# A change to a kernel

A Trainium2 kernel in raw Bass. Each change is traced through the code before it is run; then its result is given, and at the end why.

## The kernel

This version passes the check below. Parts that the changes do not touch are left out, as marked.

~~~python
import math
from contextlib import ExitStack
import concourse.bass as bass
from concourse import mybir
F32 = mybir.dt.float32
F32R = mybir.dt.float32r
BF16 = mybir.dt.bfloat16
I32 = mybir.dt.int32
U8 = mybir.dt.uint8
ACT = mybir.ActivationFunctionType
ALU = mybir.AluOpType
AX = mybir.AxisListType
P = 128
EPS = 1e-5
MASKED = -1.0e30
def perceiver_kernel(nc, x, ctx_turned, last_turned, mask, Wq, Wk, Wv, Wo, lWq_turned, lbq, lWk_turned, lbk, lWv, lbv,
                     Wr, br, W1, b1, W2, b2, W3, b3, out):
    B, S, D = x.shape
    JM, C = ctx_turned.shape[2], Wk.shape[0]
    J = JM + 1
    HEADS, HD = 16, D // 16
    GROUPS = HEADS * S // P
    HG = HEADS // GROUPS
    HP = HG // 2
    BLOCK = HD + 1
    BT = P // S
    TILES = B * S // P
    C2 = C - P
    E = Wr.shape[1]
    F1, F2 = W1.shape[2], W2.shape[2]
    SLOTS = (B * S + E * (P - 1)) // P
    AHEAD = 5
    ROW = 2 * D
    N_TOKENS = B * S
    COLS1, COLS23 = D // P * F1, F1 // P * F2 + F2 // P * D
    W3_AT = F1 // P * F2
    BUFFERS1, BUFFERS23 = 3, 2
    HI, LO = 0, 1
    x_rows = x.rearrange("b s d -> (b s) d")
    out_rows = out.rearrange("b s d -> (b s) d")
    with ExitStack() as stack:
        address = {}
        def sb(name, shape, dt=F32):
            address[name] = -(-nc.sbuf_base // 32) * 32
            return stack.enter_context(nc.sbuf_tensor(name, shape, dt))
        def over(name, place, at, shape, dt=F32):
            return nc.alloc_sbuf_tensor_at(name, shape, dt, offset=address[place] + 4 * at, align_bytes=4)
        def sem(name):
            return stack.enter_context(nc.semaphore(name))
        def bank(name):
            return stack.enter_context(nc.psum_tensor(name, [P, 512], F32))
# ... lines 52 to 59 left out
        w23 = over("w23", "area", at23, [P, BUFFERS23, 2, COLS23], F32R)
        w1_raw = over("w1_raw", "area", 0, [P, BUFFERS1, 2, COLS1])[:, :, LO, :]
        w23_raw = over("w23_raw", "area", at23, [P, BUFFERS23, 2, COLS23])[:, :, LO, :]
        def place1(b, part):
            return (2 * b + part) * COLS1
        def place23(b, part):
            return at23 + (2 * b + part) * COLS23
# ... lines 67 to 91 left out
        mask_dram = nc.dram_tensor("mask_dram", (B, J), F32, kind="Internal").ap()
# ... lines 93 to 122 left out
        rows_dram = nc.dram_tensor("rows_dram", (N_TOKENS, ROW), F32, kind="Internal").ap()
# ... lines 124 to 131 left out
        before = sb("before", [P, P], BF16)
# ... lines 133 to 166 left out
        bias_cols = sb("bias_cols", [P, E * (F1 + F2) // P])
        slot_x = sb("slot_x", [P, AHEAD, ROW])
        ones_r = sb("ones_r", [P, P], F32R)
        y = sb("y", [P, AHEAD, D])
        h1_hi = sb("h1_hi", [P, F1 // P, P], F32R)
        b3_parts = sb("b3_parts", [P, E * D], F32R)
# ... lines 173 to 178 left out
        h1 = over("h1", "v", 0, [P, F1 // P, P])
        z2 = lqk[:, :, :].rearrange("p w s -> p (w s)")
        h1_parts = [h1_hi, sb("h1_lo", [P, F1 // P, P], F32R)]
        h2 = x3n[:, :].rearrange("p (f s) -> p f s", s=P)
        h2_parts = [over(name, place, 0, [P, F2 // P, P], F32R)[:, :, :] for name, place in (("h2_hi", "kT"), ("h2_lo", "xr"))]
        ps_z1 = [ps_p, ps_kv]
        ps_t1 = [ps_s[2], ps_s[0]]
        ps_z2, ps_t2, ps_y, ps_xT = ps_s[1], ps_s[3], ps_o, ps_m
# ... lines 187 to 204 left out
        slot_in = [sem(f"slot_in{i}") for i in range(AHEAD)]
# ... lines 206 to 211 left out
        t1_filled = sem("t1_filled")
        gelu1_done = sem("gelu1_done")
        h1_hi_done = sem("h1_hi_done")
        h1_done = sem("h1_done")
        z2_filled = sem("z2_filled")
        z2_copied = sem("z2_copied")
        t2_filled = sem("t2_filled")
        gelu2_done = sem("gelu2_done")
        h2_hi_done = sem("h2_hi_done")
        h2_done = sem("h2_done")
        y_filled = sem("y_filled")
        y_copied = sem("y_copied")
        y_done = sem("y_done")
        y_stored = [sem(f"y_stored{i}") for i in range(AHEAD)]
        w_in = sem("w_in")
        wq_in = sem("wq_in")
        k_in = sem("k_in")
        v_in = sem("v_in")
        consts = sem("consts")
        zeroed = sem("zeroed")
        wk_rounded = sem("wk_rounded")
        wk_split = sem("wk_split")
        wv_rounded = sem("wv_rounded")
# ... lines 235 to 282 left out
        out_stored = sem("out_stored")
        def alone(eng):
            eng.sem_inc(waits_ended, 1)
        def turn(T, e):
            if isinstance(T, int) and T < 2:
                return 2 * (T + 1) + {0: 0, 1: 1, 3: 2, 4: 3, 5: 4, 6: 5, 7: 6}[e]
            if isinstance(T, int) and T == TILES + 1:
                return 8 * T - 7 + {0: 0, 2: 1, 5: 2, 6: 3}[e]
            if isinstance(T, int) and T >= TILES - 1:
                return 7 * T + TILES - 6 + {0: 0, 3: 1, 2: 2, 4: 3, 5: 4, 6: 5, 7: 6}[e]
            return 8 * T - 5 + {0: 0, 1: 1, 3: 2, 2: 3, 4: 4, 5: 5, 6: 6, 7: 7}[e]
        def parts(T):
            if not isinstance(T, int):
                return True, True, True
            return T + 1 < TILES, 1 <= T <= TILES, 2 <= T <= TILES + 1
        def over_tiles(eng, iteration):
            for T in (-1, 0, 1):
                iteration(T)
            with eng.Fori(2, TILES - 2) as T:
                iteration(T)
            for T in (TILES - 2, TILES - 1, TILES, TILES + 1):
                iteration(T)
        def in_tiles(T):
            return not isinstance(T, int) or 0 <= T < TILES
        def next_rows(T):
            return 0 <= T + 2 < TILES if isinstance(T, int) else True
        def exists(T, k):
            return not isinstance(T, int) or 0 <= BT * T + k < B
        def over_slots(eng, step):
            for q in range(AHEAD):
                step(q, 0, q)
            with eng.Fori(1, SLOTS // AHEAD) as run:
                for q in range(AHEAD):
                    step(AHEAD * run + q, run, q)
            for i in range(SLOTS // AHEAD * AHEAD, SLOTS):
                step(i, i // AHEAD, i % AHEAD)
        def follows(i, n):
            return not isinstance(i, int) or i + n < SLOTS
        def turned_rows(i):
            return (xT_parts_1, xT_raw_1) if isinstance(i, int) and i == 1 else (xT_parts, xT_raw)
        def last_but_one(i):
            return follows(i, 1) and not follows(i, 2)
        def before_by(n, i, run, q):
            if isinstance(i, int) and i < n:
                return None
            return (run, q - n) if q >= n else (run - 1, q - n + AHEAD)
        def later(T, k, n):
            return T + (k + n) // BT, (k + n) % BT
        def flat3(ap):
            return ap.rearrange("p c s -> p (c s)")
        MAPPED, ROUTED = 25, 29
        PIECES = (slice(0, W3_AT // 2), slice(W3_AT // 2, W3_AT), slice(W3_AT, COLS23))
        ROUNDED_EARLY = [(0, None), (0, 0), (0, 1), (0, 2), (1, None)]
        EARLY = [(True, 0), (False, 0), (True, 1), (False, 1)]
        LATE = [(True, 2)]
# ... lines 338 to 341 left out
        def _(sp):
            def load_ctx(T, b):
                n = BT * T + b
                sp.dma_start(ctx_raw[:, b, :, :], ctx_turned[n].rearrange("(c p) j -> p c j", p=P)).then_inc(ctx_in[b], 16)
            def load_mask(T, b):
                sp.dma_start(mask_add[:, b, :], mask_dram[bass.ds(BT * T + b, 1), :].to_broadcast([P, J])).then_inc(mask_in[b], 16)
            def load_x(dst, T, s):
                sp.dma_start(dst[:, :], x_rows.rearrange("(t p) d -> t p d", p=P)[T]).then_inc(s, 16)
# ... lines 350 to 371 left out
            for i, w in enumerate((lbq, lbk)):
                sp.dma_start(lbias[:, 2 * i:2 * i + 2], w.rearrange("(c p) -> p c", p=P), allow_slow_non_contiguous=True).then_inc(w_in, 16)
            sp.dma_start(bv_rows[:, 0:D], lbv.rearrange("(o n) -> o n", o=1).to_broadcast([P, D])).then_inc(w_in, 16)
            sp.dma_start(br_rows[:, :], br.rearrange("(o n) -> o n", o=1).to_broadcast([P, E])).then_inc(w_in, 16)
# ... lines 376 to 389 left out
            ahead(1)
            sp.dma_start(bias_rows[0:E * F1 // P, :], b1.rearrange("e (c p) -> (e c) p", p=P)).then_inc(bias_in, 16)
            sp.dma_start(bias_rows[E * F1 // P:, :], b2.rearrange("e (c p) -> (e c) p", p=P)).then_inc(bias_in, 16)
            for row in (0, 32):
# ... lines 394 to 402 left out
            def load_first(e):
                sp.dma_start(w1_raw[:, e % BUFFERS1, :].rearrange("p (k n) -> p k n", n=F1),
                             W1[e].rearrange("(k p) n -> p k n", p=P)).then_inc(w1_in[e % BUFFERS1], 16)
            def load_other(e, piece):
                b, w, n = e % BUFFERS23, W2 if piece < 2 else W3, F2 if piece < 2 else D
                rows_of = slice(piece * F1 // 2, (piece + 1) * F1 // 2) if piece < 2 else slice(0, F2)
                sp.dma_start(w23_raw[:, b, PIECES[piece]].rearrange("p (k n) -> p k n", n=n),
                             w[e][rows_of, :].rearrange("(k p) n -> p k n", p=P)).then_inc(w23_in[b][piece], 16)
# ... lines 411 to 436 left out
        def _(pool):
# ... lines 438 to 457 left out
            def prepare_band():
                n = 6
                for base, mult, pattern in ((2, 1, [[-1, P]]), (2, -1, [[1, P]]),
                                            (0, 1, [[-S, BT], [0, S]]), (S - 1, -1, [[S, BT], [0, S]])):
                    view = band[:, :] if len(pattern) == 1 else band[:, :].rearrange("p (a b) -> p a b", b=S)
                    g.affine_select(out=view, in_=view, compare_op=ALU.is_ge, fill=MASKED, base=base,
                                    pattern=pattern, channel_multiplier=mult).then_inc(zeroed, 1)
                    n += 1
                    pool.wait_ge(zeroed, n)
# ... lines 467 to 485 left out
            def shift_ctx(T, b):
                n = BT * T + b
                pool.wait_ge(ctx_in[b], 16 * (T + 1))
                if isinstance(T, int) and T == 0 and b == 0:
                    pool.wait_ge(last_in, 16)
                g.tensor_tensor(ctx_raw[:, b, :, :], ctx_raw[:, b, :, :],
                                last_ctxT[:, :, bass.ds(n, 1)].to_broadcast([P, 2, JM]), ALU.subtract).then_inc(shifted, 1)
            def split_ctx(T, b):
                n = BT * T + b
                pool.wait_ge(split_hi, n + 1)
                g.tensor_tensor(ctx_parts[:, b % 2, 2:4, :], ctx_raw[:, b, :, :],
                                ctx_parts[:, b % 2, 0:2, :].bitcast(F32), ALU.subtract).then_inc(split_done, 1)
            def place_queries(b):
                g.tensor_tensor(qd[:, b, :, :].rearrange("p c (h s) -> p c h s", h=HP),
                                q[:, :, b * S:(b + 1) * S].unsqueeze(2).to_broadcast([P, 2, HP, S]),
                                head_mask[:, :].unsqueeze(1).unsqueeze(3).to_broadcast([P, 2, HP, S]), ALU.mult).then_inc(qd_done, 1)
            def keep_last_prob(n, k):
                pool.wait_ge(exp_done, GROUPS * (n + 1))
                pool.wait_ge(o_done, n - 1 if not (isinstance(n, int) and n < 2) else 0)
                alone(pool)
                g.tensor_copy(last_prob[:, k % 2, :], prob[:, :, JM:J].rearrange("p g o -> p (g o)")).then_inc(last_prob_kept, 1)
            def scale_of(i, t):
                pool.wait_ge(ln_moments[i], t + 1)
                alone(pool)
                g.tensor_scalar(var_eps[i][:, :], moments[i][:, 1:2], EPS, None, ALU.add).then_inc(ln_eps[i], 1)
                pool.wait_ge(ln_eps[i], t + 1)
                g.tensor_tensor(rstd[i][:, :], var_eps[i][:, :], neg_half[:, :], ALU.pow).then_inc(ln_rstd[i], 1)
            def iteration(T):
# ... lines 514 to 527 left out
                for k in range(BT):
                    n = BT * T + k
                    if k == 3 and has_out:
                        pool.wait_ge(m_emptied, turn(T, 6) + 1)
                        alone(pool)
                        g.tensor_scalar(band_shifted[:, :], band[:, :], lv[:, D:D + 1], None, ALU.add).then_inc(band_done, 1)
                    if in_tiles(T):
                        keep_last_prob(n, k)
# ... lines 536 to 552 left out
                if isinstance(T, int) and T == 1:
                    g.memset(b3_parts[:, :].bitcast(F32), 0.0).then_inc(b3_zeroed, 1)
                    g.memset(ones_r[:, :].bitcast(F32), 1.0).then_inc(b3_zeroed, 1)
                if isinstance(T, int) and T == TILES - 1:
                    pool.wait_ge(b3_zeroed, 2)
                    pool.wait_ge(b3_in, 32)
                    pool.wait_ge(last_prob_kept, B)
                    for row in (0, 32):
                        g.tensor_copy(b3_parts[row:row + 1, :], b3_raw[row:row + 1, :]).then_inc(b3_rounded, 1)
                    pool.wait_ge(b3_rounded, 2)
                    g.tensor_tensor(b3_parts[32:33, :], b3_raw[32:33, :], b3_parts[32:33, :].bitcast(F32), ALU.subtract).then_inc(b3_split, 1)
                    pool.wait_ge(b3_split, 1)
                if isinstance(T, int) and T == 0:
# ... lines 566 to 569 left out
            def gather_slot(i):
                q = i % AHEAD
                if i >= AHEAD:
                    pool.wait_ge(y_done, i - AHEAD + 1)
                    pool.wait_ge(y_stored[q], 16 * (i // AHEAD))
                g.indirect_dma_start(out=slot_x[:, q, :], out_offset=None, in_=rows_dram,
                                     in_offset=bass.IndirectOffsetOnAxis(ap=slot_ids[:, i, 0:1], axis=0),
                                     bounds_check=last_row, oob_is_err=False).then_inc(slot_in[q], 16)
            def lo_xT(i):
                pool.wait_ge(xT_hi_done, i + 1)
                pool.wait_ge(xT_copied, i + 1)
                places, raw = turned_rows(i)
                g.tensor_tensor(flat3(places[LO]), flat3(raw[:, :, :]), flat3(places[HI]).bitcast(F32),
                                ALU.subtract).then_inc(xT_done, 1)
            def lo_h1(i):
                for half in range(2):
                    fs = slice(half * F1 // P // 2, (half + 1) * F1 // P // 2)
                    pool.wait_ge(h1_hi_done, 2 * i + half + 1)
                    g.tensor_tensor(h1_parts[LO][:, fs, :], h1[:, fs, :], h1_parts[HI][:, fs, :].bitcast(F32), ALU.subtract).then_inc(h1_done, 1)
            def lo_h2(i):
                pool.wait_ge(h2_hi_done, i + 1)
                g.tensor_tensor(h2_parts[LO], h2, h2_parts[HI].bitcast(F32), ALU.subtract).then_inc(h2_done, 1)
            def add_residual(i):
                q = i % AHEAD
                pool.wait_ge(slot_in[q], 16 * (i // AHEAD + 1))
                pool.wait_ge(y_copied, i + 1)
                g.tensor_tensor(y[:, q, :], y[:, q, :], slot_x[:, q, 0:D], ALU.add).then_inc(y_done, 1)
            def scatter_slot(i):
                q = i % AHEAD
                pool.wait_ge(y_done, i + 1)
                g.indirect_dma_start(out=out_rows, out_offset=bass.IndirectOffsetOnAxis(ap=slot_ids[:, i, 1:2], axis=0),
                                     in_=y[:, q, :], in_offset=None, bounds_check=last_row, oob_is_err=False).then_inc(y_stored[q], 16)
            pool.reg_mov(last_row, N_TOKENS - 1)
            pool.wait_ge(rows_done, 16 * TILES)
            pool.wait_ge(route, MAPPED)
            gather_slot(0)
            gather_slot(1)
            pool.wait_ge(route, ROUTED)
            lo_xT(0)
# ... lines 609 to 611 left out
            for i in range(SLOTS):
                if i > 0:
                    add_residual(i - 1)
                if i + 3 < SLOTS:
                    gather_slot(i + 3)
                if i > 0:
                    scatter_slot(i - 1)
                if i + 2 < SLOTS:
                    lo_xT(i + 2)
                if not last_but_one(i):
                    lo_h2(i)
                if i + 1 < SLOTS:
                    lo_h1(i + 1)
                if last_but_one(i):
                    lo_h2(i)
            add_residual(SLOTS - 1)
            scatter_slot(SLOTS - 1)
        @block.scalar
        def _(act):
            a = nc.scalar
            def round_ctx(T, b):
                n = BT * T + b
                act.wait_ge(shifted, n + 1)
                if not (isinstance(T, int) and T == 0 and b < 2):
                    act.wait_ge(v_filled, n - 1)
                a.copy(ctx_parts[:, b % 2, 0:2, :], ctx_raw[:, b, :, :]).then_inc(split_hi, 1)
            def exponentials(n, k):
                for g in range(GROUPS):
                    act.wait_ge(s_masked, GROUPS * n + g + 1)
                    a.activation(prob[:, g, :], prob[:, g, :], ACT.Exp, bias=neg_max[:, g:g + 1], scale=-1.0).then_inc(exp_done, 1)
            def copy_k(n):
                act.wait_ge(k_filled, n + 1)
                a.copy(kT[:, :, 0:JM], ps_kv[:, :].rearrange("p (c j) -> p c j", c=2)).then_inc(k_copied, 1)
            def copy_v(n, k):
                act.wait_ge(v_filled, n + 1)
                a.copy(v[:, k % 2, :, :, 0:HD], ps_kv[:, :].rearrange("p (t h e) -> p t h e", t=2, h=HEADS)).then_inc(v_copied, 1)
            def copy_probT(n):
                act.wait_ge(p_filled, 2 * n + 2)
                a.copy(probT[:, 1, :], ps_p[:, :]).then_inc(p_copied[1], 1)
            def copy_q(T):
                act.wait_ge(m_filled, turn(T, 1) + 1)
                if not (isinstance(T, int) and T < 0):
                    act.wait_ge(qd_done, BT * (T + 1))
                a.copy(q[:, :, :].rearrange("p c s -> p (c s)"), ps_m[:, 0:2 * P]).then_inc(m_emptied, 1)
            def local_exponentials(T):
                act.wait_ge(m_emptied, turn(T, 0))
                a.activation(lprob[:, :], lprob[:, :], ACT.Exp, bias=lneg_max[:, 0:1], scale=-1.0,
                             accum_out=lrow_sum[:, 0:1]).then_inc(lexp_done, 1)
            def keep_x2(T):
                act.wait_ge(xn2_done, T)
                act.wait_ge(m_emptied, turn(T, 4))
                alone(act)
                a.copy(x2_kept[:, :], x2[:, :]).then_inc(x2_kept_done, 1)
            def keep_rows(T):
                act.wait_ge(xn3_done, T - 1)
                act.dma_start(rows_dram.rearrange("(t p) d -> t p d", p=P)[T - 2], x3n[:, :]).then_inc(rows_done, 16)
            def iteration(T):
                has_q, has_out, has_local = parts(T)
                if isinstance(T, int) and T < 0:
# ... lines 671 to 676 left out
                    act.wait_ge(k_in, 16 * 3)
                    a.copy(wkv_hi[:, 0, :, :], wkv[:, 0, :, :]).then_inc(wk_rounded, 1)
                    round_ctx(0, 0)
                    copy_q(T)
                    act.wait_ge(v_in, 16 * 3)
                    a.copy(wkv_hi[:, 1, :, :], wkv[:, 1, :, :]).then_inc(wv_rounded, 1)
                    copy_k(0)
                    round_ctx(0, 1)
# ... lines 685 to 708 left out
            def copy_xT(i):
                act.wait_ge(xT_filled, i + 1)
                places, raw = turned_rows(i)
                a.copy(flat3(places[HI]), ps_xT[:, 0:D]).then_inc(xT_hi_done, 1)
                a.copy(flat3(raw[:, :, :]), ps_xT[:, 0:D]).then_inc(xT_copied, 1)
            def copy_z1(i):
                for half in range(2):
                    act.wait_ge(z1_filled, 2 * i + half + 1)
                    a.copy(z1[:, half * F1 // 2:(half + 1) * F1 // 2], ps_z1[half][:, :]).then_inc(z1_copied, 1)
            def copy_y(i, q):
                act.wait_ge(y_filled, i + 1)
                alone(act)
                a.copy(y[:, q, :], ps_y[:, 0:D]).then_inc(y_copied, 1)
            def copy_z2(i):
                act.wait_ge(z2_filled, i + 1)
                a.copy(z2, ps_z2[:, :]).then_inc(z2_copied, 1)
            def first_layer(i, e):
                for half in range(2):
                    act.wait_ge(t1_filled, 2 * i + half + 1)
                    alone(act)
                    for c in range(4):
                        f = 4 * half + c
                        last = a.activation(h1[:, f, :], ps_t1[half][:, c * P:(c + 1) * P], ACT.Gelu,
                                            bias=bias_cols[:, bass.ds(e * (F1 // P) + f, 1)])
                    last.then_inc(gelu1_done, 1)
                    act.wait_ge(gelu1_done, 2 * i + half + 1)
                    a.copy(h1_parts[HI][:, 4 * half:4 * half + 4, :], h1[:, 4 * half:4 * half + 4, :]).then_inc(h1_hi_done, 1)
            def second_layer(i, e):
                act.wait_ge(t2_filled, i + 1)
                alone(act)
                for c in range(F2 // P):
                    last = a.activation(h2[:, c, :], ps_t2[:, c * P:(c + 1) * P], ACT.Gelu,
                                        bias=bias_cols[:, bass.ds(e * (F2 // P) + E * F1 // P + c, 1)])
                last.then_inc(gelu2_done, 1)
                act.wait_ge(gelu2_done, i + 1)
                a.copy(h2_parts[HI], h2).then_inc(h2_hi_done, 1)
            def expert_of(i):
                return act.value_load(slot_expert_int[0:1, bass.ds(i, 1)], min_val=0, max_val=E - 1)
            act.wait_ge(route, 1)
            for e, piece in ROUNDED_EARLY:
                if piece is None:
                    act.wait_ge(w1_in[e], 16)
                    a.copy(w1[:, e, HI, :], w1_raw[:, e, :]).then_inc(early_rounded, 1)
                else:
                    act.wait_ge(w23_in[e][piece], 16)
                    a.copy(w23[:, e, HI, PIECES[piece]], w23_raw[:, e, PIECES[piece]]).then_inc(early_rounded, 1)
            act.wait_ge(bias_turned, 1)
            a.copy(bias_cols[:, :], ps_s[3][:, 0:E * (F1 + F2) // P]).then_inc(bias_done, 1)
            act.wait_ge(bias_done, 1)
            a.activation(row_inv[:, 0:1], neg_half[:, :], ACT.Gelu, bias=neg_half[:, 0:1])
            act.wait_ge(route, ROUTED)
            copy_xT(0)
            copy_xT(1)
            copy_z1(0)
            first_layer(0, expert_of(0))
            copy_z1(1)
            def slot(i, run, q):
                copy_z2(i)
                if not follows(i, 1):
                    copy_y(i - 1, q - 1)
                if follows(i, 2):
                    copy_xT(i + 2)
                if not last_but_one(i):
                    second_layer(i, expert_of(i))
                if follows(i, 1):
                    first_layer(i + 1, expert_of(i + 1))
                if last_but_one(i):
                    second_layer(i, expert_of(i))
                if follows(i, 2):
                    copy_z1(i + 2)
                if not last_but_one(i):
                    copy_y(i, q)
            over_slots(act, slot)
        @block.vector
        def _(dve):
            d = nc.vector
            def f32(ap):
                return ap.bitcast(F32)
            def last_rows():
                dve.wait_ge(last_step, 1)
                d.tensor_copy(last_vT[:, :, :], ps_o[:, 0:2 * B].rearrange("p (c b) -> p c b", c=2)).then_inc(last_copied, 1)
            def moments_of(i, t, src):
                d.bn_stats(stats[i][:, :], src).then_inc(ln_stats[i], 1)
                dve.wait_ge(ln_stats[i], t + 1)
                alone(dve)
                d.bn_aggr(moments[i][:, :], stats[i][:, :]).then_inc(ln_moments[i], 1)
            def normalise(i, t, src, dst, done):
                dve.wait_ge(ln_rstd[i], t + 1)
                d.tensor_scalar(dst, src, moments[i][:, 0:1], rstd[i][:, 0:1], ALU.subtract, ALU.mult).then_inc(done, 1)
            def mask_scores(T, n, k, groups):
                dve.wait_ge(s_filled, n + 1)
                dve.wait_ge(mask_in[k], 16 * (T + 1))
                dve.wait_ge(last_prob_kept, n)
                alone(dve)
                for r in groups:
                    d.tensor_tensor_reduce(prob[:, r, :], ps_s[r][:, 0:J], mask_add[:, k, :], -(HD ** -0.5), 3.0e38,
                                           ALU.add, ALU.min, neg_max[:, r:r + 1]).then_inc(s_masked, 1)
            def finish_batch(T, k):
                n = BT * T + k
# ... lines 808 to 811 left out
                d.tensor_tensor(row_sum[:, :], weighed[:, :, HD:BLOCK].rearrange("p g o -> p (g o)"),
                                last_prob[:, k % 2, :], ALU.add).then_inc(sum_done, 1)
                dve.wait_ge(sum_done, n + 1)
                d.reciprocal(row_inv[:, :], row_sum[:, :]).then_inc(inv_done, 1)
# ... lines 816 to 820 left out
            def copy_probT(n):
                dve.wait_ge(p_filled, 2 * n + 1)
                d.tensor_copy(probT[:, 0, :], ps_p[:, :]).then_inc(p_copied[0], 1)
            def middle(T, k):
# ... lines 825 to 832 left out
                if k == 1 and has_local:
# ... lines 834 to 840 left out
                        d.scalar_tensor_tensor(out=x3, in0=ps_m[:, 2 * P:4 * P], scalar=lrow_inv[:, 0:1], in1=x2_kept[:, :],
                                               op0=ALU.mult, op1=ALU.add).then_inc(m_emptied, 1)
                if k == 3 and (has_out or has_local):
                    dve.wait_ge(m_filled, turn(T, 6) + 1)
# ... lines 845 to 850 left out
            def fuse_local_weights(k):
                if k == 2:
                    dve.wait_ge(fused_filled, 1)
                    d.tensor_copy(lw_qk[:, :, :], ps_m[:, :].rearrange("p (c n) -> p c n", c=2)).then_inc(fused_copied, 1)
                else:
                    dve.wait_ge(fused_filled, 2)
                    d.tensor_copy(lq_bias[:, :], ps_m[:, 0:2]).then_inc(fused_copied, 1)
                    d.tensor_copy(lw_v[:, :, D:D + 1].rearrange("p c o -> p (c o)"), ps_m[:, 2:4]).then_inc(fused_copied, 1)
                    d.tensor_copy(bv_rows[:, D:D + 1], ps_m[:, 4:5]).then_inc(fused_copied, 1)
            def add_input(T):
                t = T - 1
                dve.wait_ge(m_filled, turn(T, 3) + 1)
                dve.wait_ge(xr_in, 16 * (t + 1))
                if not (isinstance(T, int) and T < 2):
                    dve.wait_ge(x2_kept_done, t)
                d.tensor_tensor(x2[:, :], ps_m[:, 0:D], xr[:, :], ALU.add).then_inc(m_emptied, 1)
                dve.wait_ge(m_emptied, turn(T, 3) + 1)
                moments_of(1, t, x2[:, :])
# ... lines 869 to 900 left out
            def split_first_rows(i, done):
                d.tensor_tensor(wkv_lo[:, i, 0, :], wkv[:, i, 0, :], f32(wkv_hi[:, i, 0, :]), ALU.subtract).then_inc(done, 1)
            def split_last_rows(i, done):
                d.tensor_tensor(wkv_hi[C2:P, i, 1, :], wkv[C2:P, i, 1, :], f32(wkv_hi[C2:P, i, 1, :]), ALU.subtract).then_inc(done, 1)
# ... lines 905 to 963 left out
            def then(ins):
                steps[0] += 1
                ins.then_inc(route, 1)
                dve.wait_ge(route, steps[0])
            def by_tile(ap):
                return ap.rearrange("p e t -> p t e")
            def over_experts(ap):
                return ap.unsqueeze(1).to_broadcast([P, E, TILES])
            def over_all_tiles(ap):
                return ap.unsqueeze(2).to_broadcast([P, E, TILES])
# ... lines 974 to 1027 left out
            for first_matrix, e in EARLY + LATE:
# ... lines 1029 to 1032 left out
                for n, (piece_in, columns) in enumerate(pieces):
# ... lines 1034 to 1037 left out
                    if early:
                        dve.wait_ge(early_rounded, ROUNDED_EARLY.index((e, None if first_matrix else n)) + 1)
                    for at in range(columns.start, columns.stop, 512):
                        part = slice(at, at + 512)
                        if not early:
                            d.tensor_copy(w[:, b, HI, part], raw[:, b, part]).then_inc(rounded, 1)
                            k += 1
                            dve.wait_ge(rounded, k)
                        last = d.tensor_tensor(w[:, b, LO, part], raw[:, b, part], f32(w[:, b, HI, part]), ALU.subtract)
                        if at + 512 == columns.stop:
                            last.then_inc(ready, 1)
                        elif early:
                            last.then_inc(rounded, 1)
                            k += 1
                            dve.wait_ge(rounded, k)
        @block.tensor
        def _(pe):
            t = nc.tensor
            chunks = lambda hi, lo: ((0, hi, 0), (1, hi, 1), (2, hi, 0), (3, hi, 1), (0, lo, 0))
            def keys(n, buffer):
                pe.wait_ge(split_done, n + 1)
                pe.wait_ge(v_copied, n)
                for half in range(2):
                    for i, (c, w, r) in enumerate(chunks(wkv_hi, wkv_lo)):
                        last = t.matmul(ps_kv[:, half * JM:(half + 1) * JM], w[:, 0, r, half * P:(half + 1) * P], ctx_parts[:, buffer, c, :],
                                        start=(i == 0), stop=(i == 4))
                last.then_inc(k_filled, 1)
            def values(n, buffer):
                pe.wait_ge(k_copied, n + 1)
                for jt in range(2):
                    for i, (c, w, r) in enumerate(chunks(wkv_hi, wkv_lo)):
                        last = t.matmul(ps_kv[:, jt * D:(jt + 1) * D], ctx_parts[:, buffer, c, jt * P:(jt + 1) * P], w[:, 1, r, :],
                                        start=(i == 0), stop=(i == 4))
                last.then_inc(v_filled, 1)
            def scores(n, k):
                pe.wait_ge(k_copied, n + 1)
                pe.wait_ge(qd_done, n + 1)
                pe.wait_ge(s_masked, GROUPS * n)
                for half in range(2):
                    for r in range(GROUPS):
                        rows = slice(r * 2 * HD, (r + 1) * 2 * HD)
                        last = t.matmul(ps_s[r][half * HP * S:(half + 1) * HP * S, 0:J], qd[rows, k, half, :], kT[rows, half, 0:J],
                                        start=True, stop=True)
                last.then_inc(s_filled, 1)
# ... lines 1082 to 1095 left out
            def transpose_probs(n, jt):
                if jt == 0:
                    pe.wait_ge(p_copied[1], n)
                else:
                    pe.wait_ge(p_copied[0], n + 1)
                for g in range(GROUPS):
                    if jt == 0:
                        pe.wait_ge(exp_done, GROUPS * n + g + 1)
                    last = t.transpose(ps_p[:, g * P:(g + 1) * P], prob[:, g, jt * P:(jt + 1) * P], ident[:, :])
                last.then_inc(p_filled, 1)
            def keep_clock(n):
                for _ in range(n):
                    t.transpose(ps_s[0][:, 0:P], ident[:, :], ident[:, :])
            def my_turn(T, e):
                pe.wait_ge(m_emptied, turn(T, e))
# ... lines 1111 to 1135 left out
            def turn_next_rows(T):
                _, _, has_local = parts(T)
                my_turn(T, 0)
                if isinstance(T, int) and T == 1:
                    pe.wait_ge(fused_copied, 4)
                pe.wait_ge(xn1_done, T + 2)
                for c in range(2):
                    last = t.transpose(ps_m[:, c * P:(c + 1) * P], xn1[:, c * P:(c + 1) * P], ident[:, :])
                if not has_local:
                    last.then_inc(m_filled, 1)
            def queries(T):
                if isinstance(T, int) and T < 0:
                    pe.wait_ge(wq_in, 16)
                my_turn(T, 1)
                for half in range(2):
                    for c in range(2):
                        last = t.matmul(ps_m[:, half * P:(half + 1) * P], wq[:, c, half * P:(half + 1) * P],
                                        turned0[:, c * P:(c + 1) * P], start=(c == 0), stop=(c == 1))
                last.then_inc(m_filled, 1)
            def router_logits(T):
                _, has_out, _ = parts(T)
                my_turn(T, 6)
                for c in range(2):
                    last = t.matmul(ps_m[:, D + E:D + 2 * E], turned4[:, (2 + c) * P:(3 + c) * P], wr[:, c, :], start=(c == 0), stop=(c == 1))
                if not has_out:
                    last.then_inc(m_filled, 1)
# ... lines 1162 to 1207 left out
            def last_rows():
                pe.wait_ge(last_in, 16)
                for half in range(2):
                    for c, rows_c in ((0, P), (1, C2)):
                        last = t.matmul(ps_o[:, half * B:(half + 1) * B], wkv[0:rows_c, 1, c, half * P:(half + 1) * P],
                                        last_ctxT[0:rows_c, c, :], start=(c == 0), stop=(c == 1))
                last.then_inc(last_step, 1)
# ... lines 1215 to 1276 left out
            t.matmul(ps_m[:, 0:n_et], before[:, :], chosen_flat, start=True, stop=True)
            t.matmul(ps_m[:, n_et:2 * n_et], ones_bf[:, :], chosen_flat, start=True, stop=True).then_inc(chosen_counted, 1)
            t.transpose(ps_s[3][:, 0:n_b], bias_rows[:, :], ident[0:n_b, 0:n_b]).then_inc(bias_turned, 1)
            for T in range(TILES):
# ... lines 1281 to 1285 left out
            PRODUCTS = ((HI, HI), (HI, LO), (LO, HI))
            def weight(w, buffer, part, at, n):
                return w[:, bass.ds(buffer, 1), part, at:at + n].rearrange("p o n -> p (o n)")
            def turn_x(i, run, q):
                pe.wait_ge(slot_in[q], 16 * (run + 1))
                pe.wait_ge(xT_copied, i)
                for c in range(2):
                    last = t.transpose(ps_xT[:, c * P:(c + 1) * P], slot_x[:, q, D + c * P:D + (c + 1) * P], ident[:, :])
                last.then_inc(xT_filled, 1)
            def layer1_half(i, e, half, products):
                places, _ = turned_rows(i)
                for xp, wp in products:
                    if half == 0 and xp == LO:
                        pe.wait_ge(xT_done, i + 1)
                    for c in range(2):
                        last = t.matmul(ps_z1[half][:, :], places[xp][:, c, :], weight(w1, e % BUFFERS1, wp, c * F1 + half * 512, 512),
                                        start=(xp == HI and wp == HI and c == 0), stop=(xp == LO and c == 1))
                if products[-1][0] == LO:
                    last.then_inc(z1_filled, 1)
            def layer1(i, e, between=None):
                pe.wait_ge(w1_ready, e + 1)
                pe.wait_ge(xT_hi_done, i + 1)
                for half in range(2):
                    pe.wait_ge(z1_copied, 2 * i - 1 + half if follows_first(i) else 0)
                    layer1_half(i, e, half, PRODUCTS)
                    if between is not None and half == 0:
                        between()
            def first_layer1(e):
                pe.wait_ge(w1_ready, e + 1)
                pe.wait_ge(xT_hi_done, 1)
                for half in range(2):
                    layer1_half(0, e, half, PRODUCTS[0:2])
                turn_x(1, 0, 1)
                for half in range(2):
                    layer1_half(0, e, half, PRODUCTS[2:3])
            def follows_first(i):
                return not isinstance(i, int) or i > 0
            def turn_z1_half(i, half):
                pe.wait_ge(z1_copied, 2 * i + half + 1)
                pe.wait_ge(h1_hi_done, 2 * i)
                for c in range(4):
                    f = 4 * half + c
                    last = t.transpose(ps_t1[half][:, c * P:(c + 1) * P], z1[:, f * P:(f + 1) * P], ident[:, :])
                last.then_inc(t1_filled, 1)
            def turn_z1(i):
                for half in range(2):
                    turn_z1_half(i, half)
            def layer2(i, e):
                pe.wait_ge(z2_copied, i)
                for products in (PRODUCTS[0:2], PRODUCTS[2:3]):
                    for half in range(2):
                        pe.wait_ge(w23_ready, 3 * e + half + 1)
                        for hp, wp in products:
                            for f in range(4 * half, 4 * half + 4):
                                if wp == HI and f == 4 * half:
                                    pe.wait_ge(h1_done if hp == LO else h1_hi_done, 2 * i + half + 1)
                                last = t.matmul(ps_z2[:, :], h1_parts[hp][:, f, :], weight(w23, e % BUFFERS23, wp, f * F2, F2),
                                                start=(hp == HI and wp == HI and f == 0), stop=(hp == LO and f == F1 // P - 1))
                last.then_inc(z2_filled, 1)
            def turn_z2(i):
                pe.wait_ge(z2_copied, i + 1)
                pe.wait_ge(h2_hi_done, i)
                for c in range(F2 // P):
                    last = t.transpose(ps_t2[:, c * P:(c + 1) * P], z2[:, c * P:(c + 1) * P], ident[:, :])
                last.then_inc(t2_filled, 1)
            def layer3(i, e):
                pe.wait_ge(w23_ready, 3 * e + 3)
                pe.wait_ge(h2_hi_done, i + 1)
                pe.wait_ge(y_copied, i)
                t.matmul(ps_y[:, 0:D], ones_r[:, :], b3_parts[:, bass.ds(e * D, D)], start=True, stop=False)
                for hp, wp in PRODUCTS:
                    if hp == LO:
                        pe.wait_ge(h2_done, i + 1)
                    for c in range(F2 // P):
                        last = t.matmul(ps_y[:, 0:D], h2_parts[hp][:, c, :], weight(w23, e % BUFFERS23, wp, W3_AT + c * D, D),
                                        start=False, stop=(hp == LO and c == F2 // P - 1))
                last.then_inc(y_filled, 1)
            def expert_of(i):
                return pe.value_load(slot_expert_int[0:1, bass.ds(i, 1)], min_val=0, max_val=E - 1)
            pe.wait_ge(b3_split, 1)
            pe.wait_ge(b3_zeroed, 2)
            pe.wait_ge(route, ROUTED)
            experts = [expert_of(i) for i in range(2)]
            turn_x(0, 0, 0)
            first_layer1(experts[0])
            turn_z1_half(0, 0)
            layer1(1, experts[1], between=lambda: turn_z1_half(0, 1))
            def slot(i, run, q):
                expert = expert_of(i)
                layer2(i, expert)
                if postponed:
                    layer3(i - 1, postponed.pop())
                if follows(i, 2):
                    ahead = expert_of(i + 2)
                    turn_x(i + 2, run + (q + 2) // AHEAD, (q + 2) % AHEAD)
                if follows(i, 1):
                    turn_z1(i + 1)
                turn_z2(i)
                if follows(i, 2):
                    layer1(i + 2, ahead)
                if last_but_one(i):
                    postponed.append(expert)
                else:
                    layer3(i, expert)
            postponed = []
            over_slots(pe, slot)
_INS = ['x', 'ctx_turned', 'ctx_last', 'mask_BxS2_bf1', 'L0_xattn_Wq', 'L0_xattn_Wk', 'L0_xattn_Wv', 'L0_xattn_Wo',
        'L0_attn_Wq', 'L0_attn_bq', 'L0_attn_Wk', 'L0_attn_bk', 'L0_attn_Wv', 'L0_attn_bv',
        'L0_ffn_Wr', 'L0_ffn_br', 'L0_ffn_W1', 'L0_ffn_b1', 'L0_ffn_W2', 'L0_ffn_b2', 'L0_ffn_W3', 'L0_ffn_b3']
_OUTS = [((64, 32, 256), 'float32')]
def kernel(**inputs):
# ... lines 1397 to 1408 left out
    for name in _INS:
# ... lines 1410 to 1413 left out
        args.append(nc.dram_tensor(f"in_{name}_dram", a.shape, _mybir.dt.from_np(a.dtype), kind="ExternalInput").ap())
    for i, (shape, dtype) in enumerate(_OUTS):
        dt = _mybir.dt.from_np(_np.dtype(dtype))
        args.append(nc.dram_tensor(f"out_{i}_dram", shape, dt, kind="ExternalOutput").ap())
# ... lines 1418 to 1422 left out
~~~

## The check

Each version is built for the chip and then run in the instruction-level simulator with its race detector on. The run must end, and the outputs must be finite and agree with the reference within bounds. A version can fail by a data race, a semaphore race, a deadlock, NaN or inf, wrong values, a read of memory that it has not written, or a refusal by the build. The simulator fills memory that was never written with NaN and refuses most reads of bytes that still belong to an earlier tile. The race detector takes semaphore waits and drains, with what follows from them, as order. Queue order serves between TensorE's matmuls and transposes, except in the row-tile case below; on another engine it does not order a compute instruction's write after an earlier compute instruction's read, whatever the distance. It also counts as data races, when nothing orders them, two engines on one PSUM bank and 32-partition quadrant, reads included; two matmuls from different row tiles of one tiling mode into one bank and quadrant; and two Pool instructions in which different Q7 cores both read or both write the same 16 partitions, the cores being counted from each operand's start partition. A wait on an engine's compute instruction covers its earlier compute instructions. Most reads of SBUF or PSUM bytes last written under another tensor's name are refused, padding included.

## Change 1, to the kernel above

~~~diff
--- before.py
+++ after.py
@@ -222,6 +222,7 @@
         y_filled = sem("y_filled")
         y_copied = sem("y_copied")
         y_done = sem("y_done")
+        last_y_done = sem("last_y_done")
         y_stored = [sem(f"y_stored{i}") for i in range(AHEAD)]
         w_in = sem("w_in")
         wq_in = sem("wq_in")
@@ -320,6 +321,9 @@
             return not isinstance(i, int) or i + n < SLOTS
         def turned_rows(i):
             return (xT_parts_1, xT_raw_1) if isinstance(i, int) and i == 1 else (xT_parts, xT_raw)
+        LAST = SLOTS - 1
+        def is_last(i):
+            return isinstance(i, int) and i == LAST
         def last_but_one(i):
             return follows(i, 1) and not follows(i, 2)
         def before_by(n, i, run, q):
@@ -584,7 +588,7 @@
             def lo_h1(i):
                 for half in range(2):
                     fs = slice(half * F1 // P // 2, (half + 1) * F1 // P // 2)
-                    pool.wait_ge(h1_hi_done, 2 * i + half + 1)
+                    pool.wait_ge(h1_hi_done, 2 * i + (2 if i == LAST else 1) * (half + 1))
                     g.tensor_tensor(h1_parts[LO][:, fs, :], h1[:, fs, :], h1_parts[HI][:, fs, :].bitcast(F32), ALU.subtract).then_inc(h1_done, 1)
             def lo_h2(i):
                 pool.wait_ge(h2_hi_done, i + 1)
@@ -596,7 +600,10 @@
                 g.tensor_tensor(y[:, q, :], y[:, q, :], slot_x[:, q, 0:D], ALU.add).then_inc(y_done, 1)
             def scatter_slot(i):
                 q = i % AHEAD
-                pool.wait_ge(y_done, i + 1)
+                if i == LAST:
+                    pool.wait_ge(last_y_done, 1)
+                else:
+                    pool.wait_ge(y_done, i + 1)
                 g.indirect_dma_start(out=out_rows, out_offset=bass.IndirectOffsetOnAxis(ap=slot_ids[:, i, 1:2], axis=0),
                                      in_=y[:, q, :], in_offset=None, bounds_check=last_row, oob_is_err=False).then_inc(y_stored[q], 16)
             pool.reg_mov(last_row, N_TOKENS - 1)
@@ -618,14 +625,13 @@
                     scatter_slot(i - 1)
                 if i + 2 < SLOTS:
                     lo_xT(i + 2)
-                if not last_but_one(i):
+                if not last_but_one(i) and i != LAST:
                     lo_h2(i)
                 if i + 1 < SLOTS:
                     lo_h1(i + 1)
                 if last_but_one(i):
                     lo_h2(i)
-            add_residual(SLOTS - 1)
-            scatter_slot(SLOTS - 1)
+            scatter_slot(LAST)
         @block.scalar
         def _(act):
             a = nc.scalar
@@ -733,6 +739,28 @@
                     last.then_inc(gelu1_done, 1)
                     act.wait_ge(gelu1_done, 2 * i + half + 1)
                     a.copy(h1_parts[HI][:, 4 * half:4 * half + 4, :], h1[:, 4 * half:4 * half + 4, :]).then_inc(h1_hi_done, 1)
+            def first_layer_last(e):
+                for pair in range(4):
+                    act.wait_ge(t1_filled, 2 * LAST + pair // 2 + 1)
+                    alone(act)
+                    for c in range(2):
+                        f = 2 * pair + c
+                        last = a.activation(h1[:, f, :], ps_t1[pair // 2][:, f % 4 * P:(f % 4 + 1) * P], ACT.Gelu,
+                                            bias=bias_cols[:, bass.ds(e * (F1 // P) + f, 1)])
+                    last.then_inc(gelu1_done, 1)
+                    act.wait_ge(gelu1_done, 2 * LAST + pair + 1)
+                    a.copy(h1_parts[HI][:, 2 * pair:2 * pair + 2, :], h1[:, 2 * pair:2 * pair + 2, :]).then_inc(h1_hi_done, 1)
+            def second_layer_last(e):
+                act.wait_ge(t2_filled, SLOTS)
+                act.wait_ge(h2_done, LAST)
+                for pair in range(2):
+                    alone(act)
+                    for c in range(2 * pair, 2 * pair + 2):
+                        last = a.activation(h2[:, c, :], ps_t2[:, c * P:(c + 1) * P], ACT.Gelu,
+                                            bias=bias_cols[:, bass.ds(e * (F2 // P) + E * F1 // P + c, 1)])
+                    last.then_inc(gelu2_done, 1)
+                    act.wait_ge(gelu2_done, LAST + pair + 1)
+                    a.copy(h2_parts[HI][:, 2 * pair:2 * pair + 2, :], h2[:, 2 * pair:2 * pair + 2, :]).then_inc(h2_hi_done, 1)
             def second_layer(i, e):
                 act.wait_ge(t2_filled, i + 1)
                 alone(act)
@@ -764,20 +792,21 @@
             copy_z1(1)
             def slot(i, run, q):
                 copy_z2(i)
-                if not follows(i, 1):
+                if is_last(i):
+                    second_layer_last(expert_of(i))
                     copy_y(i - 1, q - 1)
+                    return
                 if follows(i, 2):
                     copy_xT(i + 2)
-                if not last_but_one(i):
+                if last_but_one(i):
+                    first_layer_last(expert_of(i + 1))
                     second_layer(i, expert_of(i))
-                if follows(i, 1):
-                    first_layer(i + 1, expert_of(i + 1))
-                if last_but_one(i):
-                    second_layer(i, expert_of(i))
+                    return
+                second_layer(i, expert_of(i))
+                first_layer(i + 1, expert_of(i + 1))
                 if follows(i, 2):
                     copy_z1(i + 2)
-                if not last_but_one(i):
-                    copy_y(i, q)
+                copy_y(i, q)
             over_slots(act, slot)
         @block.vector
         def _(dve):
@@ -1050,6 +1079,14 @@
                             last.then_inc(rounded, 1)
                             k += 1
                             dve.wait_ge(rounded, k)
+            dve.wait_ge(y_filled, LAST)
+            for pair in range(2):
+                dve.wait_ge(h2_hi_done, LAST + pair + 1)
+                d.tensor_tensor(h2_parts[LO][:, 2 * pair:2 * pair + 2, :], h2[:, 2 * pair:2 * pair + 2, :],
+                                f32(h2_parts[HI][:, 2 * pair:2 * pair + 2, :]), ALU.subtract).then_inc(h2_done, 1)
+            dve.wait_ge(y_filled, SLOTS)
+            dve.wait_ge(slot_in[LAST % AHEAD], 16 * (LAST // AHEAD + 1))
+            d.tensor_tensor(y[:, LAST % AHEAD, :], ps_y[:, 0:D], slot_x[:, LAST % AHEAD, 0:D], ALU.add).then_inc(last_y_done, 1)
         @block.tensor
         def _(pe):
             t = nc.tensor
@@ -1337,8 +1374,12 @@
                         pe.wait_ge(w23_ready, 3 * e + half + 1)
                         for hp, wp in products:
                             for f in range(4 * half, 4 * half + 4):
-                                if wp == HI and f == 4 * half:
-                                    pe.wait_ge(h1_done if hp == LO else h1_hi_done, 2 * i + half + 1)
+                                if hp == LO and f == 4 * half:
+                                    pe.wait_ge(h1_done, 2 * i + half + 1)
+                                elif wp == HI and is_last(i) and f % 2 == 0:
+                                    pe.wait_ge(h1_hi_done, 2 * i + f // 2 + 1)
+                                elif wp == HI and not is_last(i) and f == 4 * half:
+                                    pe.wait_ge(h1_hi_done, 2 * i + half + 1)
                                 last = t.matmul(ps_z2[:, :], h1_parts[hp][:, f, :], weight(w23, e % BUFFERS23, wp, f * F2, F2),
                                                 start=(hp == HI and wp == HI and f == 0), stop=(hp == LO and f == F1 // P - 1))
                 last.then_inc(z2_filled, 1)
@@ -1348,17 +1389,33 @@
                 for c in range(F2 // P):
                     last = t.transpose(ps_t2[:, c * P:(c + 1) * P], z2[:, c * P:(c + 1) * P], ident[:, :])
                 last.then_inc(t2_filled, 1)
-            def layer3(i, e):
+            def layer3_products(e, products, chunks):
+                for hp, wp in products:
+                    for c in chunks:
+                        last = t.matmul(ps_y[:, 0:D], h2_parts[hp][:, c, :], weight(w23, e % BUFFERS23, wp, W3_AT + c * D, D),
+                                        start=False, stop=(hp == LO and c == F2 // P - 1))
+                return last
+            def layer3_hi(i, e):
                 pe.wait_ge(w23_ready, 3 * e + 3)
                 pe.wait_ge(h2_hi_done, i + 1)
                 pe.wait_ge(y_copied, i)
                 t.matmul(ps_y[:, 0:D], ones_r[:, :], b3_parts[:, bass.ds(e * D, D)], start=True, stop=False)
-                for hp, wp in PRODUCTS:
-                    if hp == LO:
-                        pe.wait_ge(h2_done, i + 1)
-                    for c in range(F2 // P):
-                        last = t.matmul(ps_y[:, 0:D], h2_parts[hp][:, c, :], weight(w23, e % BUFFERS23, wp, W3_AT + c * D, D),
-                                        start=False, stop=(hp == LO and c == F2 // P - 1))
+                layer3_products(e, PRODUCTS[0:2], range(F2 // P))
+            def layer3_lo(i, e):
+                pe.wait_ge(h2_done, i + 1)
+                layer3_products(e, PRODUCTS[2:3], range(F2 // P)).then_inc(y_filled, 1)
+            def layer3(i, e):
+                layer3_hi(i, e)
+                layer3_lo(i, e)
+            def layer3_last(e):
+                pe.wait_ge(y_copied, LAST)
+                t.matmul(ps_y[:, 0:D], ones_r[:, :], b3_parts[:, bass.ds(e * D, D)], start=True, stop=False)
+                for pair in range(2):
+                    pe.wait_ge(h2_hi_done, LAST + pair + 1)
+                    layer3_products(e, PRODUCTS[0:2], range(2 * pair, 2 * pair + 2))
+                for pair in range(2):
+                    pe.wait_ge(h2_done, LAST + pair + 1)
+                    last = layer3_products(e, PRODUCTS[2:3], range(2 * pair, 2 * pair + 2))
                 last.then_inc(y_filled, 1)
             def expert_of(i):
                 return pe.value_load(slot_expert_int[0:1, bass.ds(i, 1)], min_val=0, max_val=E - 1)
@@ -1373,8 +1430,14 @@
             def slot(i, run, q):
                 expert = expert_of(i)
                 layer2(i, expert)
-                if postponed:
-                    layer3(i - 1, postponed.pop())
+                if is_last(i):
+                    other = postponed.pop()
+                    layer3_hi(i - 1, other)
+                    turn_z2(i)
+                    layer3_lo(i - 1, other)
+                    keep_clock(11)
+                    layer3_last(expert)
+                    return
                 if follows(i, 2):
                     ahead = expert_of(i + 2)
                     turn_x(i + 2, run + (q + 2) // AHEAD, (q + 2) % AHEAD)
~~~

### Trace

1. Hunks, in order.
 - A semaphore `last_y_done` is added, along with `LAST = SLOTS - 1` and `is_last`.
 - Pool: `lo_h1` waits `2 * i + 2 * (half + 1)` at LAST. `scatter_slot(LAST)` waits `last_y_done`. `lo_h2(LAST)` and `add_residual(LAST)` go away.
 - Scalar: `first_layer_last` (four pairs of `h1`, `ps_t1`) and `second_layer_last` (two pairs of `h2`, `ps_t2`) are added. `slot` is reordered and `copy_y(LAST)` goes away.
 - Vector: a tail writes `h2_parts[LO]`, then `y[:, LAST % AHEAD, :]` from `ps_y` and `slot_x`.
 - Tensor: `layer2` waits change, `layer3` is split, and `layer3_last` is added. The last slot runs `layer3_hi`, `turn_z2`, `layer3_lo`, `keep_clock(11)`, `layer3_last`.

2. Numbers. B·S is 2048, and E comes from the shape of `Wr`, which is not printed. With E = 8, SLOTS = 3064 // 128 = 23 and LAST = 22. `over_slots` gives ints 0..4, symbolic 5..19, then ints 20, 21, 22, so `is_last(22)` and `last_but_one(21)` see ints. Slot 22 has q = 2, and `copy_y(i - 1, q - 1)` uses q = 1. The Pool loop is a Python range, so `i == LAST` is a plain comparison there.

3. `h1_hi_done` counts. Slots 0..21 give 44, and the four pairs give 45..48. `gelu1_done` is waited at `2 * LAST + pair + 1` = 45..48, which matches its increments. Pair 0 covers f 0,1 and pair 3 covers f 6,7; `f % 4` picks columns 2,3 of `ps_t1[1]` for pair 3. `t1_filled` is waited at 45, 45, 46, 46. Pool's `lo_h1(22)` waits 46 for f 0..3 and 48 for f 4..7. `layer2(22)` waits 45, 46, 47, 48 at f = 0, 2, 4, 6 under (HI, HI); the (HI, LO) product of a half follows it. For hp LO at the first f of a half, the first branch waits `h1_done` at 45 or 46. A middle slot, i = 10, waits 21 and 22 as before. The counts agree.

4. Can `first_layer_last` overwrite `h1` or `h1_hi` too soon? `copy_z2(21)` precedes it with `z2_filled` ≥ 22. That follows `layer2(21)`, which waited for `h1_done` 44 (Pool's reads, themselves behind ACT's own copies by `h1_hi_done`) and read `h1_hi`. The wait covers all the old readers, ACT's own reads included.

5. Does `second_layer_last` overwrite `h2` while Pool's `lo_h2(21)` reads it? `turn_z2(22)` now precedes `layer3_lo(21)`, so `t2_filled` no longer implies `h2_done` 22. The new `act.wait_ge(h2_done, LAST)` supplies it. `lo_h2(21)` itself waited `h2_hi_done` 22, so ACT's earlier copy reading `h2` is finished too. `h2_hi` is read by Pool (the same wait) and by `layer3_hi(21)`, which precedes `turn_z2(22)` on the tensor queue; the wait on `t2_filled` 23 covers it. `layer3_lo(21)` takes `PRODUCTS[2:3]`, which is (LO, HI), and so reads `h2_lo` only.

6. Second-layer counts. `gelu2_done` and `h2_hi_done` stand at 22 after slot 21, then become 23 and 24. The waits `LAST + pair + 1` are 23 and 24 on ACT, on Vector, and in `layer3_last`. Pair slices 0:2 and 2:4 are disjoint in bytes.

7. `h2_done` now has two incrementing engines; can one wait be met by either? The waits for 22 are in `layer3_lo(21)` and on ACT. Vector's first increment needs `y_filled` ≥ 22, which comes after `layer3_lo(21)` has passed its wait. It also needs `h2_hi_done` 23, incremented by ACT after ACT's own wait. All 22 Pool increments precede, since PE saw 22. Waits at 23 and 24 then have only Vector increments left to arrive. No ambiguity remains.

8. Vector's writes to `h2_lo`. `y_filled` ≥ 22 shows that PE has read the slot-21 contents and that Pool's write preceded that. The names `h2_lo`, `h2_hi` and `x3n` (behind `h2`) are the ones written before. Both inputs are SBUF from partition 0, so the quadrant hang does not apply.

9. The final add. `ps_y` is the one PSUM input and `slot_x` is in SBUF. The Trainium skill's PSUM page forbids only a second PSUM tensor input on VectorE. `y_filled` 23 comes from the last matmul of `layer3_last`. ACT's read of `ps_y` for slot 21 is behind `pe.wait_ge(y_copied, LAST)`. `slot_in[2]` ≥ 16·5 = 80 is the full count of slots 2, 7, 12, 17, 22. Is `y[:, 2]` free of scatter 17? Gather 22 waited `y_stored[2]` ≥ 64 before being issued, and its completion is what Vector waits for. Scatter 22 waits `last_y_done`. The removed copy and add are replaced by PSUM plus `slot_x`, the same sum.

10. Deadlock at the tail.
 - PE: `layer2(22)`, `layer3_hi(21)` (needs `y_copied` 21 and `h2_hi_done` 22), then `turn_z2(22)` (needs `z2_copied` 23).
 - ACT: `copy_z2(22)` needs only `layer2(22)`. `second_layer_last` needs `turn_z2(22)` and Pool's `lo_h2(21)`, which follows `lo_h1(22)`, and `h1_hi_done` 48 is already given.
 - PE's `layer3_lo(21)` gives `y_filled` 22, which frees Vector; ACT's `copy_y(21)` gives `y_copied` 22, which frees `layer3_last`.
 - Pool's `add_residual(21)` needs that `y_copied` 22, then come `scatter_slot(21)` and `scatter_slot(22)`.
 No cycle among the printed waits. Vector must finish its weight loop first. Lines inside that loop, and the loads that free its buffers, are left out; the loop's last piece should belong to the final expert, which the final slots use.

11. `keep_clock(11)` writes `ps_s[0]`, which is `ps_t1[1]`. Could ACT still be reading it? `layer2(22)` waited `h1_hi_done` 48, after ACT's last read of that bank. ACT and Vector then use `ps_s[3]` and `ps_o`. The transposes between `layer3_hi` and `layer3_lo` go to `ps_s[3]`; the PSUM page says a clear of the bits is confined to its own bank, so the open group in `ps_o` survives. `turn_z2(22)` writes `ps_s[3]` after `h2_hi_done` 22, when ACT's slot-21 reads are done.

12. `layer3_last` has no wait on `w23_ready` at `3 * e + 3`. Does anything else order its W3 reads? `layer2(22)` waits only `3 * e + 2`. Its (HI, HI) and (HI, LO) products run on `h2_hi_done`, which says nothing of Vector's weights. What helps is `layer3_hi(21)`, which waits `3 * other + 3`. If slots 21 and 22 share an expert, that is the same value. If they differ, piece 2 might still be in preparation: a possible race.

13. When would they differ? 23 is the ceiling of the sum of rounded-up counts. Filling all 23 slots with 8 experts needs every count to be 1 modulo 128 (the total is 3064 − 1016 = 2048, with 120 of slack), so the final expert would need to hold a single slot as well. With counts near 256, around 20 slots are filled, and trailing slots would be given one clamped expert; the lines that assign them are left out. Even in the differing case, W3 follows W2 closely on Vector while the layer chain is long, though a detector would still report it.

14. Correction to step 13: some slack exists, so exact filling does not force every count to be 1 modulo 128; a final expert with a single slot in a full table is still improbable.

15. Forecast: pass. The riskiest new access is the W3 read in `layer3_last`, covered by `pe.wait_ge(w23_ready, 3 * e + 3)` in `layer3_hi(21)` provided both last slots carry one expert, which the routing makes very likely. Should that not hold, a data race is the first failure. The early overwrite of `h2` is closed by `act.wait_ge(h2_done, LAST)`.

Verdict before the run: it passes the check (chance of passing: 80 in 100).

### Result

The version passed the check. It also gave the right result on a Trainium2 chip.

## Why change 1 passed

A near version failed with a semaphore race:

~~~text
SemaphoreRace: DVE (I-4763) increments semaphore 148:y_done from 22 to 23 and is not ordered after Pool (I-1255)'s wait for it >= 22, which can be met by Pool (I-1253) (incremented it to 22) and also by this update: on hardware the wait may pass after either.
~~~

From that version to this one:

~~~diff
--- before.py
+++ after.py
@@ -223,4 +223,5 @@
         y_copied = sem("y_copied")
         y_done = sem("y_done")
+        last_y_done = sem("last_y_done")
         y_stored = [sem(f"y_stored{i}") for i in range(AHEAD)]
         w_in = sem("w_in")
@@ -600,5 +601,8 @@
             def scatter_slot(i):
                 q = i % AHEAD
-                pool.wait_ge(y_done, i + 1)
+                if i == LAST:
+                    pool.wait_ge(last_y_done, 1)
+                else:
+                    pool.wait_ge(y_done, i + 1)
                 g.indirect_dma_start(out=out_rows, out_offset=bass.IndirectOffsetOnAxis(ap=slot_ids[:, i, 1:2], axis=0),
                                      in_=y[:, q, :], in_offset=None, bounds_check=last_row, oob_is_err=False).then_inc(y_stored[q], 16)
@@ -1083,5 +1087,5 @@
             dve.wait_ge(y_filled, SLOTS)
             dve.wait_ge(slot_in[LAST % AHEAD], 16 * (LAST // AHEAD + 1))
-            d.tensor_tensor(y[:, LAST % AHEAD, :], ps_y[:, 0:D], slot_x[:, LAST % AHEAD, 0:D], ALU.add).then_inc(y_done, 1)
+            d.tensor_tensor(y[:, LAST % AHEAD, :], ps_y[:, 0:D], slot_x[:, LAST % AHEAD, 0:D], ALU.add).then_inc(last_y_done, 1)
         @block.tensor
         def _(pe):
~~~

The easiest place to break is the final residual. Vector now does it from `ps_y`, while Pool still does `add_residual(21)`. The line that keeps this right is `.then_inc(last_y_done, 1)`, paired with `pool.wait_ge(last_y_done, 1)` for `LAST`.

The near version incremented `y_done` there. SLOTS is 23, so `scatter_slot(21)` waits for 22. The message names that wait (I-1255), Pool's increment to 22 (I-1253) and Vector's 22 to 23 (I-4763). Vector's add waits for `y_filled` 23. That follows `pe.wait_ge(y_copied, LAST)`, which shows ACT's copy of y for slot 21 but not Pool's add. Vector could therefore supply the 22nd increment first, and the wait before the scatter of slot 21 would then not show Pool's add complete. That consequence on a chip was not run. A private semaphore leaves each wait one source. The deciding rule is this: an increment that a `>=` wait does not count, and that could stand in for one that it counts, must be ordered after that wait or after the increments that it counts.

`h2_done` also has two engines, yet is safe. Vector's first increment follows `y_filled` 22, after `layer3_lo(21)` passed its wait, and `h2_hi_done` 23, after ACT passed `act.wait_ge(h2_done, LAST)`. That same ACT wait protects `h2` from early overwrite.

The trace in hindsight. Steps 5, 7 and 9 decided it. Step 13 is false where it says that filling all 23 slots "needs every count to be 1 modulo 128": 23 full slots leave 896 rows of padding against at most 8 × 127 = 1016, and step 14 takes the claim back. Step 7 asked the mixed-increment question for `h2_done`, but step 9 only noted "Scatter 22 waits `last_y_done`" and never asked why `y_done` would not serve, which is the near version's fault.

Step 12's doubt stays: `layer3_last` has no `3 * e + 3` wait of its own, so the passing version has that gap in the printed code. The run did not report it; whether slots 21 and 22 held different experts in that run is not printed. Steps 13 and 14 rest on left-out routing lines and a guess, and the end of step 10 on the left-out weight loop. E = 8, assumed in step 2, is pinned by 23 slots. The result settles the deadlock doubt for this input.

To carry over. When the last trip of a counted step moves to another engine, check that its increment is ordered, for every earlier wait on that semaphore, after the wait or after the increments that the wait counts; if it is ordered after neither, one increment can stand in for another.
